# A change to a kernel

A Trainium2 kernel in raw Bass. Each change is traced through the code before it is run; then its result is given, and at the end why.

## The inputs

From the reference program:

~~~python
kernel_name = 'mk_flamingo_gated_d2_seqx_r4_74d05b'
~~~

The reference program's inputs, by name, type and shape:

~~~text
x: float32 [8, 256, 256]
ctx_512: float32 [8, 120, 128]
g_xattn: float32 [2]
g_ffn: float32 [2]
L0_xattn_Wq: float32 [256, 256]
L0_xattn_bq: float32 [256]
L0_xattn_Wk: float32 [128, 256]
L0_xattn_bk: float32 [256]
L0_xattn_Wv: float32 [128, 256]
L0_xattn_bv: float32 [256]
L0_ffn_gate_w: float32 [12, 256]
L0_ffn_expert_bias: float32 [12]
L0_ffn_w1: float32 [8, 512, 256]
L0_ffn_w2: float32 [8, 256, 512]
L1_xattn_Wq: float32 [256, 256]
L1_xattn_bq: float32 [256]
L1_xattn_Wk: float32 [128, 256]
L1_xattn_bk: float32 [256]
L1_xattn_Wv: float32 [128, 256]
L1_xattn_bv: float32 [256]
L1_xattn_Wo: float32 [256, 256]
L1_xattn_bo: float32 [256]
L1_ffn_weight: float32 [256, 256]
L1_ffn_bias: float32 [256]
~~~

## The kernel

This version passes the check below. Parts that the changes do not touch are left out, as marked.

~~~python
import itertools
from contextlib import ExitStack
import concourse.bass as bass
import numpy as np
from concourse import mybir
ALU = mybir.AluOpType
ACT = mybir.ActivationFunctionType
AX = mybir.AxisListType.X
F32, F32R, BF16, F16, I32 = (mybir.dt.float32, mybir.dt.float32r, mybir.dt.bfloat16, mybir.dt.float16,
                             mybir.dt.int32)
P = 128
B, S, D = 8, 256, 256
LK = 120
U = S // P
TILES = B * U
C = D // P
E_ALL, E_FFN, FF = 12, 8, 512
FC = FF // P
WE = C * FF + FC * D
CHUNK = 512
CHUNKS = E_FFN * WE // CHUNK
LOADS = 8
# ... lines 23 to 28 stand in the diff
EPS = 1e-5
GATES = 32
FP8_MAX = 448.0
EXPONENT, HALF_BIT, LEAST = 0x7F800000, 0x00400000, 1.5 * 2.0 ** 14
BLOCK_UP, HALF_BLOCK = 1.5 * 2.0 ** 23 * P, (P - 1) / 2
class Chain:
    def __init__(self, eng, sem, tick):
        self.eng, self.sem, self.tick, self.n, self.seen = eng, sem, tick, 0, 0
    def mark(self, ins):
        ins.then_inc(self.sem, 1)
        self.n = self.n + 1
        self.seen += 1
    def settle(self):
        self.eng.wait_ge(self.sem, self.n)
    def settle_apart(self):
        wait_apart(self.eng, self.sem, self.n, self.tick)
def wait(eng, sem, value):
    if not isinstance(value, int) or value > 0:
        eng.wait_ge(sem, value)
def wait_apart(eng, sem, value, tick):
    wait(eng, sem, value)
    if not isinstance(value, int):
        eng.sem_inc(tick, 1)
def cols(i, n):
    return slice(i * n, i * n + n) if isinstance(i, int) else bass.ds(i * n, n)
def build(nc, x, ctxT, wq0T, wk0, wv0, bq0, bk0, bv0, gateT, gbias, wmoe, wq1, wk1, wv1, wo1,
          bq1, bk1, bv1, bo1, wfT, bf, gains, c_ident, c_tri, c_count, c_token, c_head, out):
    ctx = ExitStack()
    with ctx:
        HB = B // 2 * LK
        def sb(name, shape, dt=F32, stack=ctx):
            return stack.enter_context(nc.sbuf_tensor(name, shape, dt))
        def sem(name):
# ... lines 62 to 69 stand in the diff
        gains_sb = sb("gains_sb", [P, 4])
        gain = sb("gain", [P, 4])
        ones = sb("ones", [2, P])
# ... lines 73 to 80 stand in the diff
        less0 = sb("less0", [P, B, U])
        var0 = sb("var0", [P, B, U])
        rstd0 = sb("rstd0", [P, B, U])
        stat1 = sb("stat1", [P, U, 6])
# ... lines 85 to 112 left out
        wh = sb("wh", [P, E_FFN * WE], F32R, moe)
        wl = sb("wl", [P, E_FFN * WE], F32R, moe)
# ... lines 115 to 120 left out
        before = sb("before", [P, E_FFN, E_FFN], F32, con)
        token = sb("token", [P, 2 * TILES], F32, con)
# ... lines 123 to 137 left out
        xT = sb("xT", [P, 2, C * S], F32, att)
        prob = sb("prob", [P, 2, U * LK], F32, att)
        probT = sb("probT", [LK, S], F32, att)
        xT1 = sb("xT1", [P, 2, C * S], F32, att)
        xq1 = sb("xq1", [P, 2, U * D], F32, att)
        att.close()
        rt = ExitStack()
        V3 = [P, TILES, E_ALL]
        eq = sb("eq", V3, F32, rt)
        cand = sb("cand", V3, F32, rt)
        left = sb("left", V3, F32, rt)
        hot = sb("hot", [P, 2, TILES, E_ALL], F32, rt)
        top = sb("top", [P, 2, TILES], F32, rt)
        pick = sb("pick", [P, TILES], F32, rt)
        pairs = sb("pairs", [P, TILES + 1, E_FFN], BF16, rt)
        rows_up = sb("rows_up", [P, E_FFN], F32, rt)
        ahead = sb("ahead", [P, E_FFN, E_FFN], F32, rt)
        first = sb("first", [P, E_FFN], F32, rt)
        place = sb("place", [P, TILES, E_FFN], F32, rt)
        prod = sb("prod", [P, 2, TILES, E_FFN + 1], F32, rt)
        pos = sb("pos", [P, 2 * TILES], F32, rt)
        up = sb("up", [P, 2 * TILES], F32, rt)
        row = sb("row", [P, TILES, 2], F16, rt)
        col = sb("col", [P, TILES, 2], F16, rt)
        token16 = sb("token16", [P, TILES, 2], F16, rt)
        rows_are = sb("rows_are", [P, P, 2], F16, rt)
        cols_are = sb("cols_are", [P, BLOCKS, 2], F16, rt)
        onerow = sb("onerow", [P, 2, 4, P, 2], F16, rt)
        onecol = sb("onecol", [P, TILES, BLOCKS, 2], F16, rt)
        tokcol = sb("tokcol", [P, TILES, BLOCKS, 2], F16, rt)
# ... lines 168 to 173 stand in the diff
        xg = sb("xg", [P, 2, D], F32, ex_)
        xh = sb("xh", [P, 2, D], F32R, ex_)
        xl = sb("xl", [P, 2, D], F32R, ex_)
        th = sb("th", [P, FF], F32, ex_)
# ... lines 178 to 180 left out
        y_sb = sb("y_sb", [P, 2, D], F32, ex_)
        xz = sb("xz", [P, U * D], F32, ex_)
        wfm = sb("wfm", [P, C * D], F32, ex_)
        wfe = sb("wfe", [P, C * D], I32, ex_)
# ... lines 185 to 190 left out
        bo2 = sb("bo2", [2, D], F32R)
        own_col = sb("own_col", [P, NB, NB])
        own_head = sb("own_head", [P, NB])
        sel = sb("sel", [P, NB, LK], F32R)
# ... lines 195 to 201 stand in the diff
        less2 = sb("less2", [P, 2, U])
        rstd2 = sb("rstd2", [P, 2, U])
        stat3 = sb("stat3", [P, U, 6])
        mean3 = sb("mean3", [P, 2, U, 2])
# ... lines 206 to 209 left out
        xT2 = sb("xT2", [P, C, S])
        qh = sb("qh", [P, 2, C, S], F32R)
        ql = sb("ql", [P, 2, C, S], F32R)
        nm = sb("nm", [P, U, HEADS])
        nmx = sb("nmx", [P, U, P])
        nmT = sb("nmT", [P, S], F32R)
        pT = sb("pT", [LK, C, 2, 4 * S])
        vT = sb("vT", [P, C, 2 * S])
        rsum2 = sb("rsum2", [P, C, HEADS])
        att_o = sb("att_o", [P, C, U, P])
        oT = sb("oT", [P, C, S])
# ... lines 221 to 223 left out
        ye = sb("ye", [P, 2, 2 * D], I32)
        yt = sb("yt", [P, 2, 2 * D])
        y8 = sb("y8", [P, 2, 2 * D], BF16)
        y8T = sb("y8T", [P, 2, C * S], BF16)
# ... lines 228 to 233 left out
        def sems(names):
            return [sem(name) for name in names.split()]
        (ctx_in, x0_in, x_in, x_late_in, gate_in, con_in, wq_in, wv_in, cst_in, wf_in, bf_in, l1_in) = sems(
            "ctx_in x0_in x_in x_late_in gate_in con_in wq_in wv_in cst_in wf_in bf_in l1_in")
        (set_up, gain_ok, act_tick, dve_tick, pool_tick, dve_own, pool_own) = sems(
            "set_up gain_ok act_tick dve_tick pool_tick dve_own pool_own")
        p1_mm, p1_act = sems("p1_mm p1_act")
        (kt_done, kt_ok, kq_done, kq_ok, bqk_ok, v0_done, v0_ok) = sems(
            "kt_done kt_ok kq_done kq_ok bqk_ok v0_done v0_ok")
        (xq_ready, xT_done, xT_copied, scores_done, max_done, exp_done, probT_done, probT_copied, pv_done, x1_done,
         xq1_ready, xT1_done, xT1_copied, logit_done, logit_kept, var0_ok, rstd0_ok, var1_ok, rstd1_ok) = sems(
            "xq_ready xT_done xT_copied scores_done max_done exp_done probT_done probT_copied pv_done x1_done "
# ... lines 246 to 253 stand in the diff
         sel_ok, s_done, max_ok, nmx_ok, nt_done, nmT_ok, st_done, e_ok, pv_done2, vT_ok, w_done, o_ok, ot_done, oT_ok,
         bo_ok, bv_done, wo_done, x3_ok, var3_ok, rstd3_ok, xc3_ok, xn3_ok, amax_ok) = sems(
            "x2_ok st2_ok var2_ok rstd2_ok xc2_ok xn2_ok xt_done xt_ok q_done q_ok ql_ok kp_ok know_ok v_ok sel_ok "
            "s_done max_ok nmx_ok nt_done nmT_ok st_done e_ok pv_done2 vT_ok w_done o_ok ot_done oT_ok bo_ok bv_done wo_done "
            "x3_ok var3_ok rstd3_ok xc3_ok xn3_ok amax_ok")
        (red_ok, red_done, scale_ok, scale2_ok, one2_ok, bfn_ok, wf8_ok, yq_ok, ym_ok, ye_ok, yt_ok, y8_ok, y8_done, y8T_ok, acc_done,
         zf_ok, of_ok) = sems(
            "red_ok red_done scale_ok scale2_ok one2_ok bfn_ok wf8_ok yq_ok ym_ok ye_ok yt_ok y8_ok y8_done y8T_ok acc_done zf_ok "
            "of_ok")
# ... lines 263 to 269 stand in the diff
        def live(i, k, n):
            return not isinstance(i, int) or 0 <= 2 * i + k + n < BLOCKS
        def ring(n):
            return two[1 + n % 3]
# ... lines 274 to 284 left out
        IN_CTX, IN_CON, IN_CST = 16 * 3, 16 * 4, 16 * 6
        block = ctx.enter_context(nc.Block())
        P1 = [("kt1", m, h) for m in range(C) for h in range(2)] + [("v1", b, 0) for b in range(B)]
        def p1_bank(n):
# ... lines 289 to 294 stand in the diff
        def _(sp):
            xv = x.rearrange("(b p u) n -> p b (u n)", p=P, u=U)
            x4 = x_sb[:].rearrange("p (b n) -> p b n", b=B)
            sp.dma_start(ctxT_sb[:], ctxT).then_inc(ctx_in, 16)
            sp.dma_start(x4[:, 0:1, :], xv[:, 0:1, :]).then_inc(x0_in, 16)
            sp.wait_ge(wq_in, 32)
            sp.dma_start(x4[:, 1:4, :], xv[:, 1:4, :]).then_inc(x_in, 16)
            sp.dma_start(gate_sb[:, :, 0:E_ALL], gateT).then_inc(gate_in, 16)
            sp.dma_start(gbias_sb[:], gbias.partition_broadcast(P)).then_inc(gate_in, 16)
            late = [(wk1_sb[:], wk1), (wv1_sb[:], wv1), (bk1_sb[:], bk1)]
            sp.dma_start(x4[:, 4:B, :], xv[:, 4:B, :]).then_inc(x_late_in, 16)
            for m in range(LOADS):
                c = cols(m, PER_LOAD * CHUNK)
                sp.dma_start(wl[:, c].bitcast(F32), wmoe[:, c]).then_inc(chunk_in[m], 16)
                if m == 0:
                    for dst, src in late:
                        sp.dma_start(dst, src).then_inc(con_in, 16)
                    sp.dma_start(bv1_sb[:], bv1.rearrange("o (c p) -> p (o c)", p=P),
                                 allow_slow_non_contiguous=True).then_inc(con_in, 16)
# ... lines 314 to 320 stand in the diff
            sp.wait_ge(pv_done, B)
# ... lines 322 to 347 stand in the diff
                sp.dma_start(out_b[:, b:b + 1, :], of[:, b % 4:b % 4 + 1, :]).then_inc(stored[b % 4], 16)
            for k in range(4):
                sp.wait_ge(stored[k], 16 * (B // 4))
        @block.gpsimd
        def _(pool):
# ... lines 353 to 356 left out
            pool.dma_start(token[:], c_token).then_inc(cst_in, 16)
            pool.dma_start(kmask[:], c_head).then_inc(cst_in, 16)
            pool.memset(half[:], -0.5)
            pool.memset(mean0[:], EPS)
# ... lines 361 to 367 stand in the diff
                own.mark(pool.tensor_tensor(rstd_t[:, b, :], var_t[:, b, :], half[:], ALU.pow))
                own.settle()
                pool.tensor_tensor(less_t[:, b, :], less_t[:, b, :], rstd_t[:, b, :], ALU.mult).then_inc(out_sem, 1)
            def root0(b):
# ... lines 372 to 376 left out
            def low(j):
                pool.wait_ge(split_h, j + 1)
                c = cols(j, CHUNK)
                pool.tensor_tensor(wl[:, c], wl[:, c].bitcast(F32), wh[:, c], ALU.subtract).then_inc(split_l, 1)
            pieces = iter(j for j in range(CHUNKS) if j not in VECTOR_LOW)
# ... lines 382 to 395 left out
                for j in itertools.islice(pieces, LOW_LATE[t]):
                    low(j)
            pool.wait_ge(slots_kept, 1)
            def gather(n):
# ... lines 400 to 413 stand in the diff
            def root3(b):
                pool.wait_ge(var3_ok, b + 1)
                pool.tensor_tensor(rstd3[:, b % 2, :], var3[:, b % 2, :], half[:], ALU.pow).then_inc(rstd3_ok, 1)
            def split_keys(b):
                wait(pool, know_ok, b)
                own.mark(pool.tensor_copy(kpart[:, 0].bitcast(F32R), kt1[:, cols(b, C * LK)]))
                own.settle()
                pool.tensor_tensor(kpart[:, 1], kt1[:, cols(b, C * LK)], kpart[:, 0], ALU.subtract).then_inc(kp_ok, 1)
            def values_of(b):
                wait(pool, pv_done2, 4 * (b - 2))
                pool.tensor_copy(vnow[:, b % 3, :, 0:DK],
                                 v1[:, cols(b, D)].rearrange("p (h d) -> p h d", d=DK)).then_inc(v_ok, 1)
            pool.wait_ge(y_done, BLOCKS)
            split_keys(0)
# ... lines 428 to 439 stand in the diff
                    root2(t - 1)
                if 0 <= t - 4:
                    root3(t - 4)
                if 0 < t - 1 < B:
                    split_keys(t - 1)
            def scaled_up(b):
                wait(pool, ye_ok, b - 1)
                pool.tensor_scalar(ym[:, b % 2, :], xn_sb[:, cols(b, U * D)], red[:, 12:13], None,
                                   ALU.mult).then_inc(ym_ok, 1)
# ... lines 449 to 452 left out
        def _(act):
# ... lines 454 to 462 left out
            def copy_kt0(b):
                act.wait_ge(kt_done, b + 1)
                wait(act, kq_done, b - 1)
                for m in range(C):
                    ins = nc.scalar.activation(kt0[:, b % 2, m, :], bank[5][:, m * LK:(m + 1) * LK], ACT.Identity,
                                               bias=bk0_sb[:, m:m + 1])
                ins.then_inc(kt_ok, 1)
            def copy_xT(b):
                act.wait_ge(xT_done, b + 1)
                wait(act, scores_done, b - 1)
                nc.scalar.activation(xT[:, b % 2, :], bank[7][:], ACT.Copy).then_inc(xT_copied, 1)
            def exp0_of(b):
                act.wait_ge(max_done, b + 1)
                wait(act, probT_done, b - 1)
                for u in range(U):
                    ins = nc.scalar.activation(prob[:, b % 2, u * LK:(u + 1) * LK], bank[6][:, u * LK:(u + 1) * LK],
                                               ACT.Exp, bias=negmax[:, b % 2, u:u + 1])
                ins.then_inc(exp_done, 1)
            def copy_probT(b):
                act.wait_ge(probT_done, b + 1)
                wait(act, pv_done, b)
                nc.scalar.activation(probT[:], bank[0][0:LK, 0:S], ACT.Copy).then_inc(probT_copied, 1)
            def norm0(b):
                act.wait_ge(rstd0_ok, b + 1)
                wait(act, xT_done, b - 1)
                for u in range(U):
                    ins = nc.scalar.activation(xq[:, b % 2, u * D:(u + 1) * D], x_sb[:, cols(2 * b + u, D)], ACT.Identity,
                                               scale=rstd0[:, b, u:u + 1], bias=less0[:, b, u:u + 1])
                ins.then_inc(xq_ready, 1)
            def norm1(b):
# ... lines 493 to 495 left out
                for u in range(U):
                    ins = nc.scalar.activation(xq1[:, b % 2, u * D:(u + 1) * D], x_sb[:, cols(2 * b + u, D)], ACT.Identity,
                                               scale=rstd1[:, b, u:u + 1], bias=less1[:, b, u:u + 1])
# ... lines 499 to 504 stand in the diff
            def high_next(t, k):
# ... lines 506 to 512 stand in the diff
                high_next(t, 1)
                if 0 <= t - 3 < B:
                    exp0_of(t - 3)
# ... lines 516 to 524 left out
                    copy_xT(t - 1)
            for j in pieces:
                high(j)
            nc.scalar.activation(identb[:], ident[:], ACT.Copy)
# ... lines 529 to 535 stand in the diff
                act.wait_ge(p1_mm, n + 1)
                if what == "kt1":
                    half_of = kt1[:].rearrange("p (b c k) -> p b c k", b=B, c=C)[:, h * B // 2:(h + 1) * B // 2, m, :]
                    nc.scalar.activation(half_of,
                                         p1_bank(n)[:, 0:HB].rearrange("p (b k) -> p b k", k=LK), ACT.Identity,
                                         bias=bk1_sb[:, m:m + 1]).then_inc(p1_act, 1)
                else:
                    nc.scalar.activation(v1[:, m * D:(m + 1) * D], p1_bank(n)[0:LK, 0:D], ACT.Copy).then_inc(p1_act, 1)
            act.wait_ge(dif_ok, 1)
            nc.scalar.activation(ex[:], dif[:], ACT.Exp).then_inc(ex_ok, 1)
            def xh_of(i, k):
                wait(act, xgT_done, 2 * i + k + 1)
                wait(act, h_done, 2 * i + k - 1)
                nc.scalar.activation(xh[:, k, :], bank[k][:, 0:D], ACT.Copy).then_inc(xh_ok, 1)
            def th_of(i, k):
                wait(act, h_done, 2 * i + k + 1)
                wait(act, gate_ok, 2 * i + k)
                nc.scalar.activation(th[:], bank[2 + k][:], ACT.Tanh, scale=0.5).then_inc(th_ok, 1)
            def gh_of(i, k):
                wait(act, g_done, 2 * i + k + 1)
                wait(act, y_done, 2 * i + k - 1)
                nc.scalar.activation(gh[:, k, :], bank[4 + k][:], ACT.Copy).then_inc(gh_ok, 1)
            def keep_y(i, k):
                wait(act, y_done, 2 * i + k + 1)
                wait(act, y_stored[k], 16 * i)
                nc.scalar.activation(y_sb[:, k, :], bank[6 + k][:, 0:D], ACT.Copy).then_inc(y_kept, 1)
            def slot(i, k):
                if live(i, k, 0):
                    keep_y(i, k)
                if live(i, k, 4):
                    xh_of(*ahead_of(i, k, 4))
                if live(i, k, 3):
                    th_of(*ahead_of(i, k, 3))
                if live(i, k, 2):
# ... lines 570 to 575 left out
            with act.Fori(1, PAIRS - 3) as i:
                pair(i)
            for i in range(PAIRS - 3, PAIRS):
                pair(i)
            def centre2(b):
                act.wait_ge(var2_ok, b + 1)
                wait(act, xt_done, b - 1)
                for u in range(U):
                    ins = nc.scalar.activation(xq2[:, b % 2, u, :], x_sb[:, cols(2 * b + u, D)], ACT.Identity,
                                               bias=less2[:, b % 2, u:u + 1])
                ins.then_inc(xc2_ok, 1)
            def norm2(b):
                act.wait_ge(rstd2_ok, b + 1)
                act.wait_ge(xc2_ok, b + 1)
                for u in range(U):
                    ins = nc.scalar.activation(xq2[:, b % 2, u, :], xq2[:, b % 2, u, :], ACT.Copy,
                                               scale=rstd2[:, b % 2, u:u + 1])
                ins.then_inc(xn2_ok, 1)
            def copy_xT2(b):
                act.wait_ge(xt_done, b + 1)
                wait(act, q_done, b)
                nc.scalar.activation(xT2[:].rearrange("p c s -> p (c s)"), bank[0][:], ACT.Copy).then_inc(xt_ok, 1)
            def mask_keys(b):
                act.wait_ge(kp_ok, b + 1)
                wait(act, st_done, 2 * (b - 1))
                for k in range(2):
                    ins = nc.scalar.activation(know[:, b % 2, :, k, :], kpart[:].rearrange("p s (c k) -> p (s c) k", c=C),
                                               ACT.Copy, scale=kmask[:, k:k + 1])
                ins.then_inc(know_ok, 1)
            def copy_q(b):
                act.wait_ge(q_done, b + 1)
                wait(act, st_done, 2 * (b - 1))
                for m in range(C):
                    ins = nc.scalar.activation(qh[:, b % 2, m, :], bank[0][:, m * S:(m + 1) * S], ACT.Identity,
                                               bias=bq1_sb[:, m:m + 1])
                ins.then_inc(q_ok, 1)
            def copy_max(b):
                act.wait_ge(nt_done, b + 1)
                wait(act, st_done, 2 * b)
                nc.scalar.activation(nmT[:], bank[1][:, 0:S], ACT.Copy).then_inc(nmT_ok, 1)
# ... lines 616 to 619 left out
            def copy_values(b, r):
                act.wait_ge(pv_done2, 4 * b + 2 * r + 2)
                wait(act, w_done, 2 * (b - 1) + r + 1)
                nc.scalar.activation(vT[:, r, :], bank[r][:], ACT.Copy).then_inc(vT_ok, 1)
            def copy_oT(b):
                act.wait_ge(ot_done, 2 * b + 2)
                wait(act, wo_done, b)
                nc.scalar.activation(oT[:].rearrange("p c s -> p (c s)"), bank[1][:], ACT.Copy).then_inc(oT_ok, 1)
            def centre3(b):
                act.wait_ge(var3_ok, b + 1)
                for u in range(U):
                    ins = nc.scalar.activation(xn_sb[:, cols(2 * b + u, D)], x_sb[:, cols(2 * b + u, D)], ACT.Identity,
                                               bias=less3[:, b % 2, u:u + 1])
                ins.then_inc(xc3_ok, 1)
            def norm3(b):
                act.wait_ge(rstd3_ok, b + 1)
                act.wait_ge(xc3_ok, b + 1)
                for u in range(U):
                    t = cols(2 * b + u, D)
                    ins = nc.scalar.activation(xn_sb[:, t], xn_sb[:, t], ACT.Copy, scale=rstd3[:, b % 2, u:u + 1])
                ins.then_inc(xn3_ok, 1)
            act.wait_ge(l1_in, 16 * 4)
            nc.scalar.activation(one2[:], ones[:], ACT.Copy).then_inc(one2_ok, 1)
# ... lines 643 to 668 left out
            def scaled(b):
                wait(act, yt_ok, b - 2)
                nc.scalar.activation(yq[:, b % 3, :], xn_sb[:, cols(b, U * D)], ACT.Copy,
                                     scale=red[:, 6:7]).then_inc(yq_ok, 1)
            def copy_y8T(b):
                act.wait_ge(y8_done, b + 1)
                wait(act, acc_done, b - 1)
                nc.scalar.activation(y8T[:, b % 2, :], bank[2 + b % 2][:].bitcast(BF16)[:, 0:C * S],
                                     ACT.Copy).then_inc(y8T_ok, 1)
            def rescale(b):
                act.wait_ge(acc_done, b + 1)
                wait(act, of_ok, b - 1)
                nc.scalar.activation(zf[:, b % 2, :], bank[4 + b % 4][:], ACT.Copy, scale=red[:, 13:14]).then_inc(zf_ok, 1)
# ... lines 682 to 691 left out
        def _(dve):
            own = Chain(dve, dve_own, dve_tick)
            def norm_stats(b, stat_t, mean_t, less_t, var_t, out_sem):
# ... lines 695 to 702 left out
                dve.tensor_reduce(less_t[:, b, :], mean_t[:, b, :, 0:1], AX, ALU.max, negate=True)
                dve.tensor_reduce(var_t[:, b, :], mean_t[:, b, :, 1:3], AX, ALU.add).then_inc(out_sem, 1)
            def tile_of(b, u):
                return x_sb[:, cols(2 * b + u, D)]
# ... lines 707 to 709 left out
            def copy_kq(b):
                dve.wait_ge(kq_done, b + 1)
                dve.tensor_copy(kq[:, cols(b, C * LK)], bank[1][:, 0:C * LK]).then_inc(kq_ok, 1)
            def copy_bqk(b):
                dve.wait_ge(kq_done, b + 1)
                dve.tensor_copy(bqk[0:1, cols(b, LK)], bank[1][0:1, C * LK:(C + 1) * LK]).then_inc(bqk_ok, 1)
            def copy_v0(b):
                dve.wait_ge(v0_done, b + 1)
                dve.scalar_tensor_tensor(v0[:, b, 0:D], bank[4][0:LK, 0:D], gain[0:LK, 0:1], bv0g[0:LK, :], ALU.mult,
                                         ALU.add).then_inc(v0_ok, 1)
            def max0_of(b):
                dve.wait_ge(scores_done, b + 1)
                wait(dve, exp_done, b - 1)
                dve.tensor_reduce(negmax[:, b % 2, :], bank[6][:, 0:U * LK].rearrange("p (u k) -> p u k", u=U), AX,
                                  ALU.max, negate=True).then_inc(max_done, 1)
            def add_x1(b):
# ... lines 726 to 729 left out
                for u in range(U):
                    ins = dve.scalar_tensor_tensor(tile_of(b, u), at[:, u, 0:D], rsum[:, u:u + 1], tile_of(b, u), ALU.mult,
                                                   ALU.add)
# ... lines 733 to 740 left out
            def low(j):
                dve.wait_ge(split_h, j + 1)
                c = cols(j, CHUNK)
                dve.tensor_tensor(wl[:, c], wl[:, c].bitcast(F32), wh[:, c], ALU.subtract).then_inc(split_d, 1)
            def logits_of(b):
                dve.wait_ge(logit_done, b + 1)
                dve.tensor_tensor(logit[:, cols(b, U * E_ALL)].rearrange("p (u e) -> p u e", u=U),
                                  bank[5][:, 0:U * GATES].rearrange("p (u e) -> p u e", u=U)[:, :, 0:E_ALL],
                                  gbias_sb[:].rearrange("p (u e) -> p u e", u=U), ALU.add).then_inc(logit_kept, 1)
            dve.wait_ge(set_up, 1)
            def then(ins):
                own.mark(ins)
                own.settle()
            def wide(ap, n):
                return ap.unsqueeze(2).to_broadcast([P, ap.shape[1], n])
            def over(ap, n):
                return ap.unsqueeze(1).to_broadcast([P, n, ap.shape[1]])
            lg = logit[:].rearrange("p (t e) -> p t e", e=E_ALL)
            def highest(k, src, i, n):
                then(dve.tensor_reduce(top[:, k, i:n], src[:, i:n], AX, ALU.max))
            def mark_highest(k, src, i, n):
                then(dve.tensor_tensor(eq[:, i:n], src[:, i:n], wide(top[:, k, i:n], E_ALL), ALU.is_equal))
                then(dve.scalar_tensor_tensor(cand[:, i:n], eq[:, i:n], -64.0, over(count[:, 0:E_ALL], n - i), ALU.mult,
                                              ALU.add))
            def keep_first(k, i, n):
                then(dve.tensor_reduce(pick[:, i:n], cand[:, i:n], AX, ALU.min))
                then(dve.tensor_tensor(hot[:, k, i:n], cand[:, i:n], wide(pick[:, i:n], E_ALL), ALU.is_equal))
            def leave(i, n):
                then(dve.scalar_tensor_tensor(left[:, i:n], hot[:, 0, i:n], -3.0e38, lg[:, i:n], ALU.mult, ALU.add))
            for t in range(B + 9):
# ... lines 771 to 774 left out
                if t == 3:
                    dve.wait_ge(wv_in, 32)
                    dve.wait_ge(gain_ok, 1)
                    own.mark(dve.tensor_tensor(bv0g[:], bv0_sb[:], gain[:, 0:1].to_broadcast([P, D]), ALU.mult))
                    own.settle()
                    dve.wait_ge(cst_in, IN_CST)
                    dve.tensor_tensor(before[:], over(count[:, 0:E_FFN], E_FFN), wide(count[:, 0:E_FFN], E_FFN),
                                      ALU.is_lt)
# ... lines 783 to 815 left out
            dve.tensor_tensor(dif[:], top[:, 1, :], top[:, 0, :], ALU.subtract).then_inc(dif_ok, 1)
            mark_highest(1, left, 0, TILES)
            keep_first(1, 0, TILES)
            dve.tensor_tensor(pairs[:, 0:TILES], hot[:, 0, :, 0:E_FFN], hot[:, 1, :, 0:E_FFN], ALU.add).then_inc(pairs_ok, 1)
            then(dve.tensor_reduce(valid[:].rearrange("p k t -> p (k t)"),
                                   hot[:].rearrange("p k t e -> p (k t) e")[:, :, 0:E_FFN], AX, ALU.add))
            dve.tensor_scalar(prod[:, :, :, E_FFN], valid[:], -1.0, -float(FAR), ALU.add, ALU.mult)
            dve.wait_ge(wf_in, 16)
            dve.tensor_reduce(red[:, 1:2], wf_sb[:], AX, ALU.max, apply_absolute_value=True).then_inc(red_ok, 1)
            for k in range(2):
                dve.wait_ge(xn_stored[k], 16 * (B // 2))
            dve.wait_ge(rank_done, 1)
            ranks = bank[2][:, 0:P].rearrange("p (t e) -> p t e", e=E_FFN)
            then(dve.tensor_scalar(rows_up[:], bank[2][:, P:P + E_FFN], HALF_BLOCK, BLOCK_UP, ALU.add, ALU.add))
            then(dve.scalar_tensor_tensor(ahead[:], over(rows_up[:], E_FFN), -BLOCK_UP, before[:], ALU.add, ALU.mult))
            then(dve.tensor_reduce(first[:], ahead[:], AX, ALU.add))
            then(dve.tensor_tensor(place[:], over(first[:], TILES), ranks, ALU.add))
            then(dve.tensor_tensor(prod[:, :, :, 0:E_FFN], hot[:, :, :, 0:E_FFN],
                                   place[:].unsqueeze(1).to_broadcast([P, 2, TILES, E_FFN]), ALU.mult))
            then(dve.tensor_reduce(pos[:], prod[:].rearrange("p k t e -> p (k t) e"), AX, ALU.add))
            then(dve.tensor_scalar(up[:], pos[:], -HALF_BLOCK, BLOCK_UP, ALU.add, ALU.add))
            dve.tensor_scalar(col[:].rearrange("p t k -> p (t k)"), up[:], -BLOCK_UP, None, ALU.add)
            then(dve.scalar_tensor_tensor(row[:].rearrange("p t k -> p (t k)"), up[:], -BLOCK_UP, pos[:], ALU.add,
                                          ALU.subtract))
            def by_two(ap, n, m):
                return ap.unsqueeze(2).to_broadcast([P, n, m, 2])
            dve.wait_ge(iota_ok, 1)
            then(dve.tensor_tensor(onecol[:], cols_are[:].unsqueeze(1).to_broadcast([P, TILES, BLOCKS, 2]),
                                   by_two(col[:], TILES, BLOCKS), ALU.is_equal))
            then(dve.tensor_tensor(tokcol[:], onecol[:], by_two(token16[:], TILES, BLOCKS), ALU.mult))
            for n in range(4):
# ... lines 847 to 857 stand in the diff
                                               float(E_FFN ** (k + 1)), blks[:, k - 1, :] if k else blk[:, 0:BLOCKS:2],
                                               ALU.mult, ALU.add)
# ... lines 860 to 865 stand in the diff
                dve.wait_ge(ex_ok, 1)
                then(dve.tensor_scalar(dif[:], ex[:], 1.0, None, ALU.add))
                then(dve.reciprocal(wgt[:, 0, :], dif[:]))
                then(dve.tensor_tensor(wgt[:, 1, :], wgt[:, 0, :], ex[:], ALU.mult))
                then(dve.tensor_tensor(wval[:], wgt[:], valid[:], ALU.mult))
                then(dve.tensor_scalar(cw[:], wval[:].rearrange("p k t -> p (k t)"), gain[:, 1:2], 0.5, ALU.mult, ALU.mult))
                then(dve.tensor_tensor(wgt[:], wgt[:], wval[:], ALU.subtract))
                then(dve.tensor_tensor(cz[:], wgt[:, 0, :], wgt[:, 1, :], ALU.add))
                then(dve.tensor_scalar(cz[:], cz[:], gain[:, 1:2], None, ALU.mult))
            def scale_of_wf():
# ... lines 876 to 878 left out
                then(dve.tensor_scalar(red[:, 7:8], red[:, 5:6], FP8_MAX, FP8_MAX, ALU.mult, ALU.min))
# ... lines 880 to 883 left out
            def gate_of(i, k):
                wait(dve, th_ok, 2 * i + k + 1)
                wait(dve, g_done, 2 * i + k - 1)
                dve.scalar_tensor_tensor(gate[:, k, :], th[:], 1.0, bank[2 + k][:], ALU.add, ALU.mult).then_inc(gate_ok, 1)
# ... lines 888 to 890 left out
            def slot(i, k):
                if live(i, k, 4):
                    xl_of(*ahead_of(i, k, 4))
                if live(i, k, 3):
                    gate_of(*ahead_of(i, k, 3))
                if live(i, k, 2):
# ... lines 897 to 900 left out
            def pair_xz(i):
                for k in range(2):
                    slot(i, k)
                    if k == 0:
                        wait_apart(dve, xz_in, 16 * i, dve_tick)
                    t = 2 * i + (k - 2)
                    ins = dve.scalar_tensor_tensor(x_sb[:, cols(t, D)], xz[:, k * D:(k + 1) * D], cz[:, cols(t, 1)],
                                                   x_sb[:, cols(t, D)], ALU.mult, ALU.add)
# ... lines 909 to 915 left out
            with dve.Fori(1, B + 1) as i:
                pair_xz(i)
            with dve.Fori(B + 1, PAIRS - 3) as i:
                pair(i)
            for i in range(PAIRS - 3, PAIRS):
# ... lines 921 to 929 stand in the diff
                ins.then_inc(x2_ok, 1)
            def stats2(b, u):
                dve.wait_ge(x2_ok, 2 * b + u + 1)
                dve.bn_stats(stat2[:, u, :], x_sb[:, cols(2 * b + u, D)]).then_inc(st2_ok, 1)
            def spread(stat_t, mean_t, var_t, less_t, out_sem):
# ... lines 935 to 937 left out
                dve.tensor_scalar(less_t, mean_t[:, :, 0], -1.0, None, ALU.mult)
                dve.tensor_scalar(var_t, mean_t[:, :, 1], EPS, None, ALU.add).then_inc(out_sem, 1)
# ... lines 940 to 943 left out
            def low_q(b):
                dve.wait_ge(q_ok, b + 1)
                for m in range(C):
                    ins = dve.scalar_tensor_tensor(ql[:, b % 2, m, :], bank[0][:, m * S:(m + 1) * S], bq1_sb[:, m:m + 1],
                                                   qh[:, b % 2, m, :], ALU.add, ALU.subtract)
                ins.then_inc(ql_ok, 1)
            def maxima(b, u, p):
                dve.wait_ge(s_done, 2 * b + u + 1)
                src = ring(ring_of_scores(b, u) + p)[:].rearrange("p (j n) -> p j n", j=2)[:, :, 0:HG * LK]
                dve.tensor_reduce(nm[:, u, 2 * HG * p:2 * HG * (p + 1)].rearrange("p (j h) -> p j h", j=2),
                                  src.rearrange("p j (h k) -> p j h k", k=LK), AX, ALU.max, negate=True).then_inc(max_ok, 1)
# ... lines 955 to 961 left out
            def divide(b, r):
# ... lines 963 to 966 left out
                dve.tensor_tensor(att_o[:, r].rearrange("p u (h d) -> p (u h) d", d=DK), at[:, :, 0:DK],
                                  wide(rsum2[:, r, :], DK), ALU.mult).then_inc(o_ok, 1)
            def add_attention(b):
                t = cols(b, U * D)
                dve.wait_ge(wo_done, b + 1)
                dve.wait_ge(xn2_ok, b + 1)
                dve.scalar_tensor_tensor(x_sb[:, t], bank[1][:], gain[:, 2:3], x_sb[:, t], ALU.mult,
                                         ALU.add).then_inc(x3_ok, 1)
            def spread3(b):
                dve.wait_ge(x3_ok, b + 1)
                wait(dve, xn3_ok, b - 1)
                for u in range(U):
                    ins = dve.bn_stats(stat3[:, u, :], x_sb[:, cols(2 * b + u, D)])
                then(ins)
                spread(stat3, mean3[:, b % 2], var3[:, b % 2, :], less3[:, b % 2, :], var3_ok)
            def largest_of(b):
                dve.wait_ge(xn3_ok, b + 1)
                dve.tensor_reduce(amx[:, b:b + 1], xn_sb[:, cols(b, U * D)], AX, ALU.max,
                                  apply_absolute_value=True).then_inc(amax_ok, 1)
            def quantise_wf():
                then(dve.tensor_scalar(wf_sb[:], wf_sb[:], red[:, 7:8], None, ALU.mult))
                then(dve.tensor_scalar(wfm[:], wf_sb[:], 2.0 ** 20, None, ALU.mult))
                then(dve.tensor_scalar(wfe[:], wfm[:].bitcast(I32), EXPONENT, HALF_BIT, ALU.bitwise_and, ALU.bitwise_or))
                then(dve.scalar_tensor_tensor(wf_sb[:], wfe[:].bitcast(F32), LEAST, wf_sb[:], ALU.max, ALU.add))
# ... lines 991 to 994 left out
            dve.wait_ge(y_done, BLOCKS)
# ... lines 996 to 998 left out
            then(dve.scalar_tensor_tensor(bon[:], bank[1][0:2, 0:D], -1.0, bo1_sb[:], ALU.mult, ALU.subtract))
            then(dve.tensor_copy(boh[:], bon[:]))
            dve.scalar_tensor_tensor(bo2[:], boh[:].bitcast(F32), ident[0:2, 1:2], bon[:], ALU.mult,
                                     ALU.subtract).then_inc(bo_ok, 1)
            heads = ident[:].rearrange("p (j i k) -> p j i k", j=NB, k=2)[:, :, 0:NB, :]
            then(dve.tensor_reduce(own_col[:], heads, AX, ALU.add))
            then(dve.tensor_reduce(own_head[:], own_col[:].rearrange("p j i -> p i j"), AX, ALU.add))
# ... lines 1006 to 1033 left out
            dve.tensor_reduce(red[:, 0:1], amx[:], AX, ALU.max, apply_absolute_value=True).then_inc(red_ok, 1)
            dve.wait_ge(red_done, 2)
            then(dve.tensor_reduce(red[:, 2:3], bank[0][:, 0:P], AX, ALU.max))
            then(dve.reciprocal(red[:, 4:5], red[:, 2:3]))
            then(dve.tensor_scalar(red[:, 6:7], red[:, 4:5], FP8_MAX, FP8_MAX, ALU.mult, ALU.min))
            dve.sem_inc(scale_ok, 1)
            then(dve.tensor_scalar(red[:, 12:13], red[:, 6:7], 2.0 ** 20, None, ALU.mult))
            dve.tensor_scalar(ym[:, 0, :], xn_sb[:, 0:U * D], red[:, 12:13], None, ALU.mult).then_inc(ym_ok, 1)
            then(dve.reciprocal(red[:, 8:9], red[:, 6:7]))
            dve.tensor_scalar(red[:, 13:14], red[:, 8:9], red[:, 9:10], None, ALU.mult).then_inc(scale2_ok, 1)
            def exponents(b):
                dve.wait_ge(ym_ok, b + 1)
                wait(dve, y8_ok, b - 1)
                dve.tensor_scalar(ye[:, b % 2, :], ym[:, b % 2, :].bitcast(I32), EXPONENT, HALF_BIT, ALU.bitwise_and,
                                  ALU.bitwise_or).then_inc(ye_ok, 1)
            def push(b):
# ... lines 1050 to 1052 left out
                dve.scalar_tensor_tensor(yt[:, b % 2, :], ye[:, b % 2, :].bitcast(F32), LEAST, yq[:, b % 3, :], ALU.max,
                                         ALU.add).then_inc(yt_ok, 1)
# ... lines 1055 to 1059 left out
            def add_ffn(b):
                dve.wait_ge(zf_ok, b + 1)
                wait(dve, stored[b % 4], 16 * (b // 4))
                dve.scalar_tensor_tensor(of[:, b % 4, :], zf[:, b % 2, :], gain[:, 3:4], x_sb[:, cols(b, U * D)],
                                         ALU.mult, ALU.add).then_inc(of_ok, 1)
            exponents(0)
            push(0)
            then(dve.tensor_scalar(red[0:2, 14:15], red[0:2, 6:7], red[0:2, 7:8], -1.0, ALU.mult, ALU.mult))
            pull(0)
            dve.wait_ge(bf_in, 16)
            then(dve.tensor_scalar(bfp[:], bf_sb[:], red[0:2, 14:15], None, ALU.mult))
            then(dve.tensor_copy(bfh[:], bfp[:]))
            dve.scalar_tensor_tensor(bfn[:], bfh[:].bitcast(F32), ident[0:2, 1:2], bfp[:], ALU.mult,
# ... lines 1073 to 1084 left out
        def _(pe):
            pe.wait_ge(ctx_in, IN_CTX)
            def keys0(b):
                wait(pe, kt_ok, b)
                for m in range(C):
                    ins = pe.matmul(bank[5][:, m * LK:(m + 1) * LK], wk0_sb[:, m * P:(m + 1) * P], ctxT_sb[:, cols(b, LK)],
# ... lines 1091 to 1104 left out
            def values0(b):
                wait(pe, v0_ok, b)
                wait(pe, xT1_copied, b - 5)
                pe.matmul(bank[4][0:LK, 0:D], ctxT_sb[:, cols(b, LK)], wv0_sb[:], start=True, stop=True).then_inc(v0_done, 1)
            def transposes(dst, src):
                for c in range(C):
                    for u in range(U):
                        ins = pe.transpose(dst[:, c * S + u * P:c * S + u * P + P],
# ... lines 1113 to 1118 left out
            def scores0(b):
# ... lines 1120 to 1123 left out
                pe.matmul(bank[6][:, 0:U * LK], ones[0:1, :],
                          bqk[0:1, cols(b, LK)].unsqueeze(1).to_broadcast([1, U, LK]), start=True, stop=False,
                          skip_group_check=True)
                for u in range(U):
                    for c in range(C):
                        k = b * C * LK + c * LK
                        ins = pe.matmul(bank[6][:, u * LK:(u + 1) * LK], xT[:, b % 2, c * S + u * P:c * S + u * P + P],
# ... lines 1131 to 1152 left out
            def gate_of(b):
# ... lines 1154 to 1157 left out
                for u in range(U):
                    for c in range(C):
                        ins = pe.matmul(bank[5][:, u * GATES:(u + 1) * GATES], xT1[:, b % 2, c * S + u * P:c * S + u * P + P],
# ... lines 1161 to 1211 left out
            pe.wait_ge(pairs_ok, 1)
# ... lines 1213 to 1217 left out
            ins.then_inc(rank_done, 1)
            whole(1, 1, 4)
            products1(8, len(P1))
            for n in range(4):
                pe.wait_ge(onerow_ok, n + 1)
# ... lines 1223 to 1225 left out
                ins.then_inc(onerow_used if n < 3 else slots_done, 1)
# ... lines 1227 to 1232 left out
            pe.wait_ge(split_l, CHUNKS - len(VECTOR_LOW))
            pe.wait_ge(split_d, len(VECTOR_LOW))
            busy(bank[5], 3)
            pe.wait_ge(blocks_kept, 1)
# ... lines 1237 to 1239 left out
            def y_of(i, k, e):
                wait(pe, gl_ok, 2 * i + k + 1)
                wait(pe, y_kept, 2 * i + k - 1)
# ... lines 1243 to 1393 left out
            pe.wait_ge(y_kept, BLOCKS)
# ... lines 1395 to 1492 left out
~~~

## The check

Each version is built for the chip and then run in the instruction-level simulator with its race detector on. The run must end, and the outputs must be finite and agree with the reference within bounds. A version can fail by a data race, a semaphore race, a deadlock, NaN or inf, wrong values, a read of memory that it has not written, or a refusal by the build. The simulator fills memory that was never written with NaN and refuses most reads of bytes that still belong to an earlier tile.

## Change 1, to the kernel above

~~~diff
--- before.py
+++ after.py
@@ -23,6 +23,7 @@
 PER_LOAD = CHUNKS // LOADS
 BLOCKS = 2 * TILES + E_FFN - 1
 PAIRS = (BLOCKS + 1) // 2
+Y_ROWS, ZEROS = 1 + 2 * TILES * P + 2 * P, 4 * CHUNK
 HEADS, DK = 16, 16
 NB = 4
 HG = HEADS // NB
@@ -62,8 +63,8 @@
             return ctx.enter_context(nc.semaphore(name))
         two = [ctx.enter_context(nc.psum_tensor(f"two{i}", [P, 1024], F32)) for i in range(4)]
         bank = [two[i // 2][:, i % 2 * 512:i % 2 * 512 + 512] for i in range(8)]
-        xn_d = nc.dram_tensor("xn_d", [B * S, D], F32).ap()
-        y_d = nc.dram_tensor("y_d", [BLOCKS * P, D], F32).ap()
+        xn_d = nc.dram_tensor("xn_d", [1 + B * S, D], F32).ap()
+        y_d = nc.dram_tensor("y_d", [Y_ROWS, D], F32).ap()
         x_sb = sb("x_sb", [P, TILES * D])
         ident = sb("ident", [P, P])
         identb = sb("identb", [P, P], BF16)
@@ -73,8 +74,9 @@
         half = sb("half", [P, U])
         cw = sb("cw", [P, 2 * TILES])
         cz = sb("cz", [P, TILES])
-        pos_i = sb("pos_i", [P, 2 * TILES], I32)
+        unit = sb("unit", [P, 2])
         slot_i = sb("slot_i", [P, BLOCKS], I32)
+        goal_i = sb("goal_i", [P, BLOCKS], I32)
         blk_i = sb("blk_i", [P, PAIRS], I32)
         stat0 = sb("stat0", [P, U, 6])
         mean0 = sb("mean0", [P, B, U, 3])
@@ -168,6 +170,9 @@
         cmp = sb("cmp", [P, BLOCKS + 4, E_FFN - 1], F32, rt)
         blk = sb("blk", [P, BLOCKS + 4], F32, rt)
         blks = sb("blks", [P, 2, PAIRS], F32, rt)
+        spare = sb("spare", [P, 2], F32, rt)
+        second = sb("second", [P, BLOCKS], F32, rt)
+        unused = sb("unused", [P, BLOCKS], F32, rt)
         rt.close()
         con.close()
         ex_ = ExitStack()
@@ -195,7 +200,7 @@
         kpart = sb("kpart", [P, 2, C * LK])
         know = sb("know", [P, 2, 2 * C, 2, LK], F32R)
         vnow = sb("vnow", [LK, 3, HEADS, 2 * DK])
-        yg = sb("yg", [P, 2, U, 2, D])
+        yg = sb("yg", [P, 2, 2, U, D])
         stat2 = sb("stat2", [P, U, 6])
         mean2 = sb("mean2", [P, 2, U, 2])
         var2 = sb("var2", [P, 2, U])
@@ -246,8 +251,9 @@
             "xq1_ready xT1_done xT1_copied logit_done logit_kept var0_ok rstd0_ok var1_ok rstd1_ok")
         xn_stored = [sem(f"xn_stored{k}") for k in range(2)]
         split_h, split_l, split_d = sems("split_h split_l split_d")
-        (pairs_ok, rank_done, dif_ok, ex_ok, onerow_ok, onerow_used, slots_done, slots_kept, blocks_kept, iota_ok) = sems(
-            "pairs_ok rank_done dif_ok ex_ok onerow_ok onerow_used slots_done slots_kept blocks_kept iota_ok")
+        (pairs_ok, rank_done, dif_ok, ex_ok, onerow_ok, onerow_used, slots_done, slots_kept, blocks_kept, goals_kept, iota_ok, zero_ok, zeroed) = sems(
+            "pairs_ok rank_done dif_ok ex_ok onerow_ok onerow_used slots_done slots_kept blocks_kept goals_kept iota_ok "
+            "zero_ok zeroed")
         (xz_in, xz_used, xgT_done, xh_ok, xl_ok, h_done, th_ok, gate_ok, g_done, gh_ok, gl_ok, y_done, y_kept) = sems(
             "xz_in xz_used xgT_done xh_ok xl_ok h_done th_ok gate_ok g_done gh_ok gl_ok y_done y_kept")
         (x2_ok, st2_ok, var2_ok, rstd2_ok, xc2_ok, xn2_ok, xt_done, xt_ok, q_done, q_ok, ql_ok, kp_ok, know_ok, v_ok,
@@ -263,7 +269,7 @@
         chunk_in = [sem(f"chunk_in{k}") for k in range(LOADS)]
         gathered = [sem(f"gathered{k}") for k in range(2)]
         y_stored = [sem(f"y_stored{k}") for k in range(2)]
-        y_here = [[sem(f"y_here{k}{u}") for u in range(U)] for k in range(2)]
+        y_here = [sem(f"y_here{k}") for k in range(2)]
         stored = [sem(f"stored{k}") for k in range(4)]
         def ahead_of(i, k, n):
             return i + (k + n) // 2, (k + n) % 2
@@ -289,6 +295,7 @@
             return bank[(0, 1, 6, 7)[n % 4]]
         HIGH_FROM, LOW_FROM = (8, 2, 2, 2), (4, 4, 9, 3)
         EARLY, FAR = TILES - 2 * U, 64 * P
+        AHEAD, ZERO_LOADS = 6, 1 + 2 * TILES * D // ZEROS
         VECTOR_LOW, VECTOR_FROM = (7, 10, 13, 16), 5
         LOW_LATE = {B: 3, B + 1: 4, B + 2: 3, B + 3: 2, B + 4: CHUNKS}
         @block.sync
@@ -314,7 +321,7 @@
             sp.dma_start(wf_sb[:], wfT).then_inc(wf_in, 16)
             for b in range(B):
                 sp.wait_ge(xq1_ready, b + 1)
-                sp.dma_start(xn_d.rearrange("(b p u) n -> b p (u n)", p=P, u=U)[b],
+                sp.dma_start(xn_d[1:, :].rearrange("(b p u) n -> b p (u n)", p=P, u=U)[b],
                              xq1[:, b % 2, :]).then_inc(xn_stored[b % 2], 16)
             for k in range(2):
                 sp.wait_ge(xn_stored[k], 16 * (B // 2))
@@ -322,26 +329,19 @@
             for dst, src in ((wq1_sb, wq1), (bq1_sb, bq1), (wo1_sb, wo1)):
                 sp.dma_start(dst[:], src).then_inc(l1_in, 16)
             sp.dma_start(bo1_sb[:], bo1.partition_broadcast(2)).then_inc(l1_in, 16)
-            xn_b = xn_d.rearrange("(b p u) n -> b p (u n)", p=P, u=U)
-            def load_xz(b):
+            xn_b = xn_d[1:, :].rearrange("(b p u) n -> b p (u n)", p=P, u=U)
+            sp.wait_ge(y_kept, 1)
+            for b in range(B):
                 wait(sp, xz_used, b)
-                sp.dma_start(xz[:], xn_b[b if isinstance(b, int) else bass.ds(b, 1)]).then_inc(xz_in, 16)
-            def store_y(i):
-                for k in range(2):
-                    if live(i, k, 0):
-                        wait(sp, y_kept, 2 * i + k + 1)
-                        rows = cols(2 * i + k, P)
-                        sp.dma_start(y_d[rows, :], y_sb[:, k, :]).then_inc(y_stored[k], 16)
-            store_y(0)
-            load_xz(0)
-            with sp.Fori(1, B) as i:
-                store_y(i)
-                load_xz(i)
-            with sp.Fori(B, PAIRS - 1) as i:
-                store_y(i)
-            store_y(PAIRS - 1)
+                sp.dma_start(xz[:], xn_b[b]).then_inc(xz_in, 16)
             sp.wait_ge(y_done, BLOCKS)
             sp.dma_start(bf_sb[:], bf.partition_broadcast(2)).then_inc(bf_in, 16)
+            for k in range(2):
+                sp.wait_ge(y_stored[k], 16 * ((BLOCKS + 1 - k) // 2))
+            y_b = y_d[1:1 + 2 * TILES * P, :].rearrange("(k b p u) n -> b p k (u n)", k=2, p=P, u=U)
+            for b in range(B):
+                wait(sp, x2_ok, 2 * (b - 1))
+                sp.dma_start(yg[:, b % 2].rearrange("p k u n -> p k (u n)"), y_b[b]).then_inc(y_here[b % 2], 16)
             out_b = out.rearrange("(b p u) n -> p b (u n)", p=P, u=U)
             for b in range(B):
                 sp.wait_ge(of_ok, b + 1)
@@ -361,7 +361,10 @@
             pool.memset(mean1[:], EPS)
             pool.memset(v0[:, :, D:D + 1], 1.0)
             pool.memset(gate_sb[:, :, E_ALL:GATES], 0.0)
+            pool.memset(unit[:, 0:1], 1.0)
+            pool.memset(unit[:, 1:2], -1.0)
             pool.memset(ones[:], 1.0).then_inc(set_up, 1)
+            pool.memset(wh[:, E_FFN * WE - ZEROS:].bitcast(F32), 0.0).then_inc(zero_ok, 1)
             pool.wait_ge(set_up, 1)
             own = Chain(pool, pool_own, pool_tick)
             def root(b, rstd_t, var_t, less_t, out_sem):
@@ -400,14 +403,18 @@
                 wait(pool, xgT_done, n - 1)
                 pool.indirect_dma_start(xg[:, n % 2, :], None, xn_d, bass.IndirectOffsetOnAxis(
                     ap=slot_i[:, n:n + 1], axis=0)).then_inc(gathered[n % 2], 16)
+            def scatter(n):
+                pool.wait_ge(y_kept, n + 1)
+                pool.indirect_dma_start(y_d, bass.IndirectOffsetOnAxis(ap=goal_i[:, n:n + 1], axis=0),
+                                        y_sb[:, n % 2, :], None).then_inc(y_stored[n % 2], 16)
+            for n in range(AHEAD):
+                gather(n)
+            pool.wait_ge(goals_kept, 1)
+            pool.wait_ge(zeroed, 16 * ZERO_LOADS)
             for n in range(BLOCKS):
-                gather(n)
-            def fetch(b, u):
-                wait(pool, x2_ok, 2 * (b - 2) + u + 1)
-                for k in range(2):
-                    t = (2 * b + u) + k * TILES
-                    pool.indirect_dma_start(yg[:, b % 2, u, k, :], None, y_d, bass.IndirectOffsetOnAxis(
-                        ap=pos_i[:, t:t + 1], axis=0)).then_inc(y_here[b % 2][u], 16)
+                if n + AHEAD < BLOCKS:
+                    gather(n + AHEAD)
+                scatter(n)
             def root2(b):
                 pool.wait_ge(var2_ok, b + 1)
                 pool.tensor_tensor(rstd2[:, b % 2, :], var2[:, b % 2, :], half[:], ALU.pow).then_inc(rstd2_ok, 1)
@@ -428,12 +435,7 @@
             pool.memset(vnow[:, :, :, DK + 1:2 * DK], 0.0)
             pool.memset(vnow[:, :, :, DK:DK + 1], 1.0)
             values_of(0)
-            for k in range(2):
-                pool.wait_ge(y_stored[k], 16 * ((BLOCKS + 1 - k) // 2))
             for t in range(B + 4):
-                if t < B:
-                    for u in range(U):
-                        fetch(t, u)
                 if 0 < t - 1 < B:
                     values_of(t - 1)
                 if 0 <= t - 1 < B:
@@ -499,6 +501,8 @@
                 ins.then_inc(xq1_ready, 1)
             def high(j):
                 act.wait_ge(chunk_in[j // PER_LOAD], 16)
+                if j >= CHUNKS - ZEROS // CHUNK:
+                    act.wait_ge(zeroed, 16 * ZERO_LOADS)
                 c = cols(j, CHUNK)
                 nc.scalar.activation(wh[:, c], wl[:, c].bitcast(F32), ACT.Copy).then_inc(split_h, 1)
             pieces = iter(range(CHUNKS))
@@ -506,7 +510,15 @@
                 if t >= HIGH_FROM[k]:
                     for j in itertools.islice(pieces, 1):
                         high(j)
+            def clear_y():
+                act.wait_ge(zero_ok, 1)
+                act.dma_start(xn_d[0:1, :], wh[0:1, E_FFN * WE - D:].bitcast(F32)).then_inc(zeroed, 16)
+                y_p = y_d[1:1 + 2 * TILES * P, :].rearrange("(p r) n -> p (r n)", p=P)
+                for c in range(0, 2 * TILES * D, ZEROS):
+                    act.dma_start(y_p[:, c:c + ZEROS], wh[:, E_FFN * WE - ZEROS:].bitcast(F32)).then_inc(zeroed, 16)
             for t in range(B + 9):
+                if t == B - 1:
+                    clear_y()
                 if t < B:
                     copy_kt0(t)
                 high_next(t, 0)
@@ -529,7 +541,10 @@
             nc.scalar.activation(rows_are[:], count[:].unsqueeze(2).to_broadcast([P, P, 2]), ACT.Copy, scale=-1.0)
             nc.scalar.activation(cols_are[:], count[:, 0:BLOCKS].unsqueeze(2).to_broadcast([P, BLOCKS, 2]), ACT.Copy,
                                  scale=float(P))
-            nc.scalar.activation(token16[:].rearrange("p t k -> p (t k)"), token[:], ACT.Copy).then_inc(iota_ok, 1)
+            for k in range(2):
+                ins = nc.scalar.activation(token16[:, cols(k, TILES // 2), :].rearrange("p t k -> p (t k)"),
+                                           token[:, cols(k, TILES)], ACT.Identity, scale=1.0 - 2 * k, bias=unit[:, k:k + 1])
+            ins.then_inc(iota_ok, 1)
             act.wait_ge(con_in, IN_CON)
             act.wait_ge(pv_done, B)
             for n, (what, m, h) in enumerate(P1):
@@ -847,11 +862,15 @@
                 wait(dve, onerow_used, n - 1)
                 dve.tensor_tensor(onerow[:, n % 2], rows_are[:].unsqueeze(1).to_broadcast([P, 4, P, 2]),
                                   by_two(row[:, 4 * n:4 * n + 4], 4, P), ALU.is_equal).then_inc(onerow_ok, 1)
-            dve.tensor_scalar(pos_i[:], pos[:], float(BLOCKS * P - 1), None, ALU.min)
+            dve.tensor_scalar(spare[:], token[:, 0:2], 2.0 * TILES * P + 1.0, None, ALU.add)
             then(dve.scalar_tensor_tensor(cmp[:], over(first[:, 1:E_FFN], BLOCKS + 4), 1.0 / P,
                                           wide(count[:, 0:BLOCKS + 4], E_FFN - 1), ALU.mult, ALU.is_le))
             dve.wait_ge(slots_done, 1)
-            dve.tensor_copy(slot_i[:], bank[3][:, 0:BLOCKS]).then_inc(slots_kept, 1)
+            dve.tensor_reduce(slot_i[:], bank[3][:, 0:BLOCKS].unsqueeze(2), AX, ALU.max,
+                              apply_absolute_value=True).then_inc(slots_kept, 1)
+            dve.tensor_scalar(second[:], bank[3][:, 0:BLOCKS], 0.0, float(TILES * P), ALU.is_lt, ALU.mult)
+            for k in range(2):
+                dve.tensor_scalar(unused[:, k::2], bank[3][:, k:BLOCKS:2], 0.0, spare[:, k:k + 1], ALU.is_equal, ALU.mult)
             then(dve.tensor_reduce(blk[:], cmp[:], AX, ALU.add))
             for k, n in enumerate((1, 3, 4)):
                 ins = dve.scalar_tensor_tensor(blk_i[:] if k == 2 else blks[:, k, :], blk[:, n:n + BLOCKS:2],
@@ -860,6 +879,9 @@
                 if k < 2:
                     then(ins)
             ins.then_inc(blocks_kept, 1)
+            then(dve.tensor_tensor(second[:], second[:], unused[:], ALU.add))
+            dve.wait_ge(slots_kept, 1)
+            dve.tensor_tensor(goal_i[:], slot_i[:], second[:], ALU.add).then_inc(goals_kept, 1)
             dve.wait_ge(red_done, 1)
             own.mark(dve.tensor_reduce(red[:, 3:4], bank[4][:, 0:P], AX, ALU.max))
             def weights():
@@ -921,9 +943,9 @@
                 pair(i)
             def combine(b, u):
                 t = cols(2 * b + u, D)
-                dve.wait_ge(y_here[b % 2][u], 32 * (b // 2 + 1))
+                dve.wait_ge(y_here[b % 2], 16 * (b // 2 + 1))
                 for k in range(2):
-                    ins = dve.scalar_tensor_tensor(x_sb[:, t], yg[:, b % 2, u, k, :],
+                    ins = dve.scalar_tensor_tensor(x_sb[:, t], yg[:, b % 2, k, u, :],
                                                    cw[:, cols((2 * b + u) + k * TILES, 1)], x_sb[:, t], ALU.mult, ALU.add)
                     if k == 0:
                         then(ins)
~~~

### Trace

1. Hunks in order.
- Constants: `Y_ROWS` = 1+4096+256 = 4353, `ZEROS` = 2048.
- `xn_d` becomes 2049 rows and `y_d` 4353.
- `pos_i` goes; `unit`, `goal_i`, `spare`, `second`, `unused` arrive; `yg` is reordered to `[P, 2, 2, U, D]`.
- Semaphores `goals_kept`, `zero_ok`, `zeroed` are added; `y_here` shrinks to two.
- `AHEAD` = 6, `ZERO_LOADS` = 1+8192/2048 = 5.
- SP: offset `xn_d` views, no `store_y`, new `yg` loads.
- Pool: memsets of `unit` and the `wh` tail, gathers six ahead, scatters, no `fetch`.
- ACT: `clear_y`, a wait in `high`, signed `token16`.
- DVE: `spare`, `slot_i` by reduce, `second`, `unused`, `goal_i`, new `combine` wait.

2. Signed tokens. `row` and `col` are flat over (k t), since `pos` is reduced from "p k t e". `token16[:, cols(k, TILES // 2), :]` covers flat entries 16k..16k+15, one choice each. k=0 stores token+1, k=1 stores -(token+1). Is fp16 exact? The largest magnitude is 2048, which fp16 holds exactly. One slot receives at most one pair, and an invalid pair sits at 64*128, beyond 39 blocks, so `bank[3]` holds ±(token+1) or 0. A -0.0 product still equals 0.0.

3. `unit` is a new bias for ACT. Pool writes it before the `ones` memset and the `wh` memset; ACT's `act.wait_ge(zero_ok, 1)` in `clear_y` at t=7 comes before the token16 activations, and that increment sits on a later Pool memset. The older memsets hang on `set_up` in the same manner; completion of a later Pool instruction is signalled when all eight cores are done, and each core takes instructions in order, as the Trainium skill's GPSIMD page describes. Closed.

4. Zeroing. The memset covers `wh` columns 14336..16383, chunks 28..31. `clear_y` sends one row to `xn_d[0:1]` and four [128, 2048] pieces over rows 1..4096 of `y_d`: 8192 columns per partition, all covered. `zeroed` reaches 5*16 = 80, and only 80 is waited for, so shared counting among the five DMAs is harmless: the Trainium skill's DMA page says only the full count means landed.
Can ACT overwrite the zeros early? `high(28)` waits for 80. Can that wait hang? High pieces start at t=2, three a step, so 15 are done when t=7 begins and `clear_y` is issued; piece 28 comes later. No cycle.

5. Is row 0 of `xn_d` written before a gather reads it? The first six gathers precede `pool.wait_ge(zeroed, ...)`. The chain is: ACT `high(28)` waits for `zeroed`, `for j in pieces: high(j)` ends before `iota_ok`, DVE waits for `iota_ok` before `onecol`, PE forms slots, DVE raises `slots_kept`, Pool gathers. Ordered. Rows 1..2048 are ordered by DVE's `xn_stored` waits before the ranks.

6. `slot_i` by `tensor_reduce` over `[P, 39, 1]` with ALU.max and absolute value: one PSUM input, SBUF int32 output, values up to 2048. No accumulation occurs in a max of one element. The Trainium skill does not say whether a builder check objects to int32 here; nothing printed shows a refusal.

7. Goals. First choice: token+1, rows 1..2048. Second: +2048, rows 2049..4096. Unused: `spare` = token[:, 0:2]+4097, which is 4097+2p+parity if `c_token` holds b*256+2p+u as the row layout demands; the top is 4352, inside 4353. `unused[:, 0::2]` has 20 columns and `bank[3][:, 0:39:2]` has 20; parity 1 has 19 and 19.
Visibility: `spare` precedes `then(cmp)`, whose settle follows it on the in-order engine. `second` and `unused` precede `then(blk)`. `slot_i` is covered by `dve.wait_ge(slots_kept, 1)`. The last add follows a settle.

8. Bank 3 is read twice more after `slots_kept`. Could PE write it meanwhile? The extra reads stand before the `blk` settle and `blocks_kept`, and PE's printed wait for `blocks_kept` precedes the expert pipeline. PE lines 1227-1232 are left out; the diff does not alter PE.

9. New late reads of `rt` tiles (`second`, `unused`) after gathering starts: does `ex_` overlay them? `rt` up to `cmp` adds to about 17 KiB, so these lie at least 17 KiB into the shared region. Of `ex_`, only `xg` (0-2 KiB) and `xh` (2-4 KiB) can be written without DVE progress. `gate` and its followers come after DVE's `goal_i` in its order, and `y_sb` and `xz` after those. No overlap in time.

10. Scatter against scatter. Blocks n and n+1 use spare rows of different parity, and token rows are distinct, so concurrent scatters write disjoint rows. Blocks n and n+2 share spare rows: scatter n+2 waits for `y_kept` n+3, and `keep_y` of n+2 first waits for `y_stored[k]` ≥ 16*(i+1), meaning scatter n landed. The same wait protects `y_sb`. Against the clear: `pool.wait_ge(zeroed, 80)`.

11. Deadlock on Pool. Pass n issues `gather(n+6)`, waiting for `xgT_done` ≥ n+5, then `scatter(n)`. Trip 0: gather 6 needs block 4 transposed. ACT's `xh_of` runs four ahead, so block 4 is transposed in slot 0 at the latest, needing no scatter. Middle, n=20: block 24 by slot 20; `y_of` 20 needs `y_kept` 19 (block 18), whose keep needs scatter 16, long issued. Last: n=32 gathers 38; n=33..38 only scatter. Supply: block 25's gather is issued in pass 19 after scatter 18, needing block 18 kept and block 23 transposed. `goals_kept` needs no later Pool work, and gather 5 needs only PE transposes after `blocks_kept`. No cycle.

12. SP. Loads of `xz` wait for `y_kept` 1 then `xz_used` b; DVE's pair i in 1..8 waits for 16*i, met by load i-1. Then the `y_stored` waits are 16*20 and 16*19, matching 20 even and 19 odd blocks. Load b into `yg[b % 2]` waits for `x2_ok` 2(b-1): b=2 waits for 2 (combine 0 finished), b=7 for 12. `combine` waits for 16*(b//2+1); one load per semaphore is in flight. The row view (k b p u) matches goals 1+k*2048+b*256+2p+u. The old `fetch` also had `y_done` and `y_stored` before touching `yg`'s overlaid memory. Output stores follow all loads without circularity.

13. Pool's lost `y_stored` waits: `split_keys(0)` and the `vnow` memsets already ran ahead of them; later Pool work awaits `var2_ok`, itself behind `y_here`, or repeats the same buffers. Nothing is exposed.

14. Weighing. No certain fault appears. The riskiest new access is the gather of zero row 0 before Pool's own `zeroed` wait, closed by `high`'s `act.wait_ge(zeroed, 16 * ZERO_LOADS)` ahead of `iota_ok`; next is the reuse of spare rows, closed by `wait(act, y_stored[k], 16 * i)`. What remains is a builder objection to the int32 reduce, or a detector that treats a scatter as touching all of `y_d`. The forecast is a pass.

Verdict before the run: it passes the check (chance of passing: 77 in 100).

### Result

The version passed the check. It also gave the right result on a Trainium2 chip.

## Why change 1 passed

A near version failed with a data race:

~~~text
RaceCondition: Single-core race (core 0)
WRITE(y_d) without proper synchronization with prior op WRITE(y_d) that updates y_stored1 to 208, but this WRITE only waited on y_stored1 >= 192. Both are SDMA packets (numbered per (queue, engine) ring, over the whole run, in the order their producers registered them): prior is packet #63 on SWDGE queue 0 (qPoolDynamic) engine 7; current is packet #65 on SWDGE queue 0 (qPoolDynamic) engine 7: same ring (engine 7), but no packet from #63 up to (not including) #65 carries DMB or WB, and a bit on the later packet itself orders nothing before it. Remedy: DMB or WB on the earlier packet (or one be [cut]
[cut]
~~~

From that version to this one (the hunks that bear on the fault; 2 others are left out):

~~~diff
--- before.py
+++ after.py
@@ -24,5 +24,5 @@
 BLOCKS = 2 * TILES + E_FFN - 1
 PAIRS = (BLOCKS + 1) // 2
-Y_ROWS, ZEROS = 2 * TILES * P + 2 * P, 4 * CHUNK
+Y_ROWS, ZEROS = 1 + 2 * TILES * P + 2 * P, 4 * CHUNK
 HEADS, DK = 16, 16
 NB = 4
@@ -171,5 +171,5 @@
         blk = sb("blk", [P, BLOCKS + 4], F32, rt)
         blks = sb("blks", [P, 2, PAIRS], F32, rt)
-        spare = sb("spare", [P, 1], F32, rt)
+        spare = sb("spare", [P, 2], F32, rt)
         second = sb("second", [P, BLOCKS], F32, rt)
         unused = sb("unused", [P, BLOCKS], F32, rt)
@@ -865,5 +863,5 @@
                 dve.tensor_tensor(onerow[:, n % 2], rows_are[:].unsqueeze(1).to_broadcast([P, 4, P, 2]),
                                   by_two(row[:, 4 * n:4 * n + 4], 4, P), ALU.is_equal).then_inc(onerow_ok, 1)
-            dve.tensor_scalar(spare[:], token[:, 0:1], 2.0 * TILES * P + 1.0, None, ALU.add)
+            dve.tensor_scalar(spare[:], token[:, 0:2], 2.0 * TILES * P + 1.0, None, ALU.add)
             then(dve.scalar_tensor_tensor(cmp[:], over(first[:, 1:E_FFN], BLOCKS + 4), 1.0 / P,
                                           wide(count[:, 0:BLOCKS + 4], E_FFN - 1), ALU.mult, ALU.is_le))
@@ -872,5 +870,6 @@
                               apply_absolute_value=True).then_inc(slots_kept, 1)
             dve.tensor_scalar(second[:], bank[3][:, 0:BLOCKS], 0.0, float(TILES * P), ALU.is_lt, ALU.mult)
-            dve.tensor_scalar(unused[:], bank[3][:, 0:BLOCKS], 0.0, spare[:], ALU.is_equal, ALU.mult)
+            for k in range(2):
+                dve.tensor_scalar(unused[:, k::2], bank[3][:, k:BLOCKS:2], 0.0, spare[:, k:k + 1], ALU.is_equal, ALU.mult)
             then(dve.tensor_reduce(blk[:], cmp[:], AX, ALU.add))
             for k, n in enumerate((1, 3, 4)):
~~~

The easiest place to break was scatter against scatter. All scatters write `y_d`, and two adjacent blocks can be in flight together: `scatter(n)` waits only for `y_kept`, and `keep_y` waits for the earlier scatter of the same parity. Rows of real pairs are distinct, so only the spare rows of empty slots can collide. Here `unused[:, k::2]` takes `spare[:, k:k + 1]`, with `spare` built from `token[:, 0:2]`. Given the row layout, even blocks use rows 4097+2p and odd ones 4098+2p, up to 4352 of 4353. Blocks n and n+2 share rows but are ordered by `wait(act, y_stored[k], 16 * i)`.

The near version used `token[:, 0:1]` for every block. Its message fits blocks 25 and 26 (likely; it names no block). The 13th odd scatter brings `y_stored1` to 208, while block 26 inherits only block 25's `keep_y` wait of 192. Block 27 would have inherited 208.

The rule, from the message and the Trainium skill's DMA page: sharing a ring does not order two DMAs' writes; the completion semaphore does. The spare rows are never read (`y_b` stops at row 4096), so harm on a chip looks unlikely; not run.

The trace in hindsight. The forecast was right. Step 10 decided it: different parity for n and n+1, and `y_stored[k]` for n and n+2. Its count holds: block n+2 waits for 16*(i+1), exactly scatter n's increment.

One count is false: step 8 says that bank 3 is read twice more after `slots_kept`, but three instructions read it there, one for `second` and two in the `unused` loop. All three stand before `blocks_kept`, so the step's conclusion holds. Recounted: 15 high pieces before t=7, `zeroed` 80, `y_stored` 16*20 and 16*19, top spare row 4352.

Step 11's "needs only PE transposes" is too narrow: gather 5 needs block 3 transposed, that block lands in `bank[1]`, and `xh_of` on ACT must first have read block 1 from there; this adds no wait on later Pool work. The PE side of it rested on left-out lines, as did step 8's view of bank 3 between the printed waits. Step 7 assumed the contents of `c_token`.

The pass settles step 14's two doubts: the int32 reduce builds, and the detector does not treat each scatter as touching all of `y_d`. Step 14 ranked the zero row above the spare rows; the near run shows the spare rows were the live risk.

To carry over. When indirect scatters send unused slots to dummy rows, find which scatters can be in flight together from the buffer-reuse waits, and check that those never share a dummy row, since a shared DMA ring does not order their writes.
